# A change to a kernel

A Trainium2 kernel in raw Bass. Each change is traced through the code before it is run; then its result is given, and at the end why.

## The inputs

From the reference program:

~~~python
kernel_name = 'mk_adj_preln_d1_adj_r2_5b83a6'
_drawn_inputs = setup_inputs
def setup_inputs(seed: int=0):
    np.random.seed(seed)
    _w = jnp.asarray
    def _rec_inputs():
        import jax
        import jax.numpy as jnp
        _gk = jax.random.key(seed)
        x = 0.0001732 + 1 * jax.random.normal(jax.random.fold_in(_gk, 1), (5120, 64), jnp.float32)
        _a = jax.random.bernoulli(jax.random.fold_in(_gk, 2), 0.000390625, (5120, 5120))
        _af = _a.astype(jnp.float32)
        _af = _af * jax.random.uniform(jax.random.fold_in(_gk, 3), (5120, 5120), jnp.float32, 0.05, 0.02)
        adj = _af
        return (x, adj)
    x, adj = _rec_inputs()
    def _L0_gnn_setup():
        import jax, jax.numpy as jnp
        import numpy as np
        N_USERS = 2048
        N_ITEMS = 3072
        EMB = 64
        LN_EPS = 1e-05
        key = jax.random.key(seed)
        ks = jax.random.split(key, 10)
        N = N_USERS + N_ITEMS
        ego = jax.random.normal(ks[0], (N, EMB), jnp.float32)
        adj = (jax.random.uniform(ks[1], (N, N), jnp.float32) < 0.01).astype(jnp.float32) * 0.02
        xav = float(np.sqrt(6.0 / (EMB + EMB)))
        W_u = jax.random.uniform(ks[2], (EMB, EMB), jnp.float32, -xav, xav)
        W_i = jax.random.uniform(ks[3], (EMB, EMB), jnp.float32, -xav, xav)
        diag_u = jax.random.uniform(ks[4], (N_USERS,), jnp.float32, 0.99, 1.01)
        diag_i = jax.random.uniform(ks[5], (N_ITEMS,), jnp.float32, 0.99, 1.01)
        par_u = jax.random.uniform(ks[6], (2,), jnp.float32, 0.0, 0.99)
        par_i = jax.random.uniform(ks[7], (2,), jnp.float32, 0.0, 0.99)
        ln_gamma = jnp.ones((EMB,), jnp.float32)
        ln_beta = jnp.zeros((EMB,), jnp.float32)
        return {'ego_embeddings': ego, 'adj': adj, 'W_u': W_u, 'diag_u': diag_u, 'par_u': par_u, 'W_i': W_i, 'diag_i': diag_i, 'par_i': par_i, 'ln_gamma': ln_gamma, 'ln_beta': ln_beta}
    _L0_gnn_all = _L0_gnn_setup()
    _L0_gnn_in = {k: v for k, v in _L0_gnn_all.items() if k in ('W_u', 'diag_u', 'par_u', 'W_i', 'diag_i', 'par_i', 'ln_gamma', 'ln_beta')}
    del _L0_gnn_all
    return {'x': x, 'adj': adj, 'L0_gnn_W_u': _L0_gnn_in['W_u'], 'L0_gnn_diag_u': _L0_gnn_in['diag_u'], 'L0_gnn_par_u': _L0_gnn_in['par_u'], 'L0_gnn_W_i': _L0_gnn_in['W_i'], 'L0_gnn_diag_i': _L0_gnn_in['diag_i'], 'L0_gnn_par_i': _L0_gnn_in['par_i'], 'L0_gnn_ln_gamma': _L0_gnn_in['ln_gamma'], 'L0_gnn_ln_beta': _L0_gnn_in['ln_beta']}
def setup_inputs(seed=0):
    import zlib
    import numpy as np
    out = dict(_drawn_inputs(seed))
    spreads = {'L0_gnn_ln_gamma': (1.0, 0.2), 'L0_gnn_ln_beta': (0.0, 0.1)}
    factors = {'L0_gnn_diag_u': 8.0, 'L0_gnn_W_i': 4.257, 'L0_gnn_diag_i': 8.0}
    for name, (base, spread) in spreads.items():
        noise = np.random.default_rng([zlib.crc32(name.encode()), seed]).standard_normal(out[name].shape)
        drawn = base * np.exp(spread * noise) if base else spread * noise
        out[name] = jnp.asarray(drawn.astype(out[name].dtype))
    for name, factor in factors.items():
        out[name] = (out[name] * factor).astype(out[name].dtype)
    return out
~~~

## The kernel

This version passes the check below. Parts that the changes do not touch are left out, as marked.

~~~python
import numpy as np
import concourse.bass as bass
from concourse import mybir
from contextlib import ExitStack
FP32 = mybir.dt.float32
ALU = mybir.AluOpType
ACT = mybir.ActivationFunctionType
AX = mybir.AxisListType
P = 128
N = 5120
D = 64
USERS = 2048
EPS = 1e-5
TILES = N // P
USER_TILES = USERS // P
ITEM_TILES = TILES - USER_TILES
CHUNK = 8
CHUNKS = TILES // CHUNK
W = 256
KB = W // P
STRIPS = N // W
PAIRS = STRIPS // 2
WARM_UP = (10, 14, 6)
TURN = 16
Q = 32
QUADRANTS = P // Q
KQ = W // Q
ROWS4 = CHUNKS - 1
LAST = CHUNKS - 1
HALF = CHUNK // 2
COPIES = [(u, a) for a in range(QUADRANTS) for u in range(QUADRANTS)]
POOL_COPIES, ACT_COPIES = COPIES[0:6], COPIES[6:16]
def gnn_kernel(nc, x, adj, w_u, diag_u, par_u, w_i, diag_i, par_i, gamma, beta, out):
# ... lines 34 to 43 left out
    with ctx:
        def sb(name, shape):
            return ctx.enter_context(nc.sbuf_tensor(name, shape, FP32))
        def sem(name):
            return ctx.enter_context(nc.semaphore(name))
# ... lines 49 to 53 left out
        e_sb = sb("e_sb", [P, TILES, D])
        tT_hi = sb("tT_hi", [P, W])
        tT_sb = sb("tT_sb", [P, 2, W])
        tT_q = sb("tT_q", [P, 2, W])
        t_rep = sb("t_rep", [P, 2, KQ, D])
        ident = sb("ident", [P, P])
        center = sb("center", [P, P])
        center_gamma = sb("center_gamma", [P, P])
        vectors = sb("vectors", [P, 2 * D + 4])
        gamma_sb, beta_sb, par_sb = vectors[:, 0:D], vectors[:, D:2 * D], vectors[:, 2 * D:2 * D + 4]
        eps_sb = sb("eps_sb", [P, 1])
        zero_sb = sb("zero_sb", [P, 1])
        warm = sb("warm", [P, 1])
        var1 = sb("var1", [P, CHUNKS, CHUNK])
        std1 = sb("std1", [P, CHUNKS, CHUNK])
        first = at[:, 1, :, :, :, :].rearrange("p k h g n -> p (k h g n)")
        first_e = e_sb[:, :, :].rearrange("p r d -> p (r d)")
        last_ = a_in[:, 0:CHUNKS, :, :].rearrange("p s r m -> p (s r m)")
        def cut(base, at_, *shape):
            n = int(np.prod(shape))
            v = base[:, at_:at_ + n]
# ... lines 75 to 85 left out
        row0 = cut(first, at_, 2 * D + 4); at_ += 2 * D + 4
        ones = cut(first, at_, P); at_ += P
# ... lines 88 to 93 left out
        yT = cut(last_, at_, CHUNKS, 512); at_ += CHUNKS * 512
        sq1 = cut(last_, at_, CHUNKS, 512); at_ += CHUNKS * 512
        y_sb = cut(last_, at_, TILES, D); at_ += TILES * D
        assert at_ <= CHUNKS * CHUNK * W
        acc = ctx.enter_context(nc.psum_tensor("acc", [P, CHUNKS, 512], FP32))
        t_ps = ctx.enter_context(nc.psum_tensor("t_ps", [P, 2, 512], FP32))
        turn1 = ctx.enter_context(nc.psum_tensor("turn1", [P, 512], FP32))
        y_banks = {LAST: (t_ps[:, 0, :], t_ps[:, 1, :]), 0: (acc[:, 0, :], acc[:, 1, :]), 1: (acc[:, 2, :], acc[:, 3, :]),
                   2: (acc[:, LAST, :], turn1[:, :]), 3: (t_ps[:, 0, :], t_ps[:, 1, :])}
        turn = [turn1, t_ps[:, 1, :]]
        quarters = [acc[:, 0, :], acc[:, 1, :], turn1[:, :], acc[:, LAST, :]]
        x_landed = [sem(f"x_landed{c}") for c in range(CHUNKS)]
        diag_landed = sem("diag_landed")
        par_landed = sem("par_landed")
# ... lines 108 to 111 left out
        affine_spread = sem("affine_spread")
        affine_made = sem("affine_made")
        w_landed = sem("w_landed")
        a_landed = [sem(f"a_landed{s}") for s in range(2 * CHUNKS)]
        eps_made = sem("eps_made")
        ident_made = sem("ident_made")
        center_made = sem("center_made")
        center_gamma_made = sem("center_gamma_made")
        w2_zeroed = sem("w2_zeroed")
        pool_order = sem("pool_order")
        dve_order = sem("dve_order")
# ... lines 123 to 138 left out
        projected = [[sem(f"projected{b}_{c}") for c in range(CHUNKS)] for b in range(2)]
        turned = [[sem(f"turned{b}_{g}") for g in range(ROWS4)] for b in range(2)]
        last_moved = [sem(f"last_moved{b}") for b in range(2)]
        last_turned = [sem(f"last_turned{b}") for b in range(2)]
        tT_hi_copied = sem("tT_hi_copied")
        tT_made = sem("tT_made")
        tT_spread = sem("tT_spread")
        t_made = sem("t_made")
        applied = [sem(f"applied{b}") for b in range(2)]
        last_applied = [sem(f"last_applied{b}") for b in range(2)]
        rows4_final = sem("rows4_final")
        last_final = sem("last_final")
        yT_copied = sem("yT_copied")
        yT_last_copied = sem("yT_last_copied")
        y_centered = sem("y_centered")
        squared1 = sem("squared1")
        var1_made = sem("var1_made")
        std1_made = sem("std1_made")
        y_times_gamma = sem("y_times_gamma")
        y_scaled = sem("y_scaled")
        y_made = [sem(f"y_made{c}") for c in range(CHUNKS)]
        out_stored = sem("out_stored")
        ORDER = [LAST] + list(range(ROWS4))
        def by_half(t, c):
            return t[:, c * CHUNK:(c + 1) * CHUNK, :].rearrange("p (h r) d -> p r h d", h=2)
        def by_pair(t):
            return t.rearrange("p (r h d) -> p r h d", h=2, d=D)
        def quadrant_copy(b, u, a):
            src = a_in[u * Q:(u + 1) * Q, b * CHUNKS + LAST, :, :].rearrange("p r (k g i) -> p k r g i", k=KB,
                                                                          g=QUADRANTS)
            dst = moved[a * Q:(a + 1) * Q, b, :].rearrange("p (k r g i) -> p k r g i", k=KB, g=QUADRANTS, i=Q)
            return dst[:, :, :, u, :], src[:, :, :, a, :]
        def wait_move(engine, i, b, peeled):
            if not peeled:
                engine.wait_ge(last_turned[b], i * TURN)
            engine.wait_ge(a_landed[b * CHUNKS + LAST], (i + 1) * TURN)
        with nc.Block() as block:
            @block.sync
            def _(sp):
                for c in range(CHUNKS):
                    sp.dma_start(resid[:, c * CHUNK:(c + 1) * CHUNK, :], x_rows[c]).then_inc(x_landed[c], 16)
                sp.wait_ge(w2_zeroed, 2)
                for w2, w in ((w2_u, w_u), (w2_i, w_i)):
                    sp.dma_start(w2[0:D, 0:D], w).then_inc(w_landed, 16)
                    sp.dma_start(w2[D:P, D:P], w).then_inc(w_landed, 16)
                def load(b, c, column):
                    slot = b * CHUNKS + c
                    sp.dma_start(a_in[:, slot, :, :], adj_rows[c][:, :, bass.ds(column, W)])\
                        .then_inc(a_landed[slot], 16)
                for b in range(2):
                    for c in range(CHUNKS):
                        load(b, c, b * W)
                with sp.Fori(1, PAIRS) as i:
                    for b in range(2):
                        for c in range(CHUNKS):
                            sp.wait_ge(projected[b][c], i * TURN)
                            if c < ROWS4:
                                sp.wait_ge(turned[b][c], i * TURN)
                            else:
                                sp.wait_ge(last_moved[b], i * TURN)
                            load(b, c, (i * 2 + b) * W)
                for c in ORDER:
                    sp.wait_ge(y_made[c], 1)
                    sp.dma_start(out_rows[c], y_sb[:, c * CHUNK:(c + 1) * CHUNK, :]).then_inc(out_stored, 16)
                sp.wait_ge(out_stored, 16 * CHUNKS)
            @block.gpsimd
            def _(pool):
                gp = nc.gpsimd
                gp.memset(row0, 0.0).then_inc(row0_zeroed, 1)
                gp.memset(w2_u, 0.0).then_inc(w2_zeroed, 1)
                gp.memset(w2_i, 0.0).then_inc(w2_zeroed, 1)
                gp.memset(eps_sb[:, :], EPS).then_inc(eps_made, 1)
                gp.memset(ones, 1.0).then_inc(ones_made, 1)
                gp.memset(ident[:, :], 0.0).then_inc(pool_order, 1)
                gp.memset(center[:, :], 0.0).then_inc(pool_order, 1)
                gp.memset(zero_sb[:, :], 0.0).then_inc(pool_order, 1)
                pool.wait_ge(pool_order, 1)
                gp.affine_select(out=ident[:, :], in_=ident[:, :], compare_op=ALU.not_equal, fill=1.0,
                                 base=0, pattern=[[-1, P]], channel_multiplier=1).then_inc(ident_made, 1)
                pool.wait_ge(pool_order, 3)
                pool.wait_ge(ident_made, 1)
                gp.memset(center[0:D, 0:D], -1.0 / D).then_inc(pool_order, 1)
                gp.memset(center[D:P, D:P], -1.0 / D).then_inc(pool_order, 1)
                pool.wait_ge(pool_order, 5)
                gp.affine_select(out=center[:, :], in_=center[:, :], compare_op=ALU.not_equal, fill=1.0 - 1.0 / D,
                                 base=0, pattern=[[-1, P]], channel_multiplier=1).then_inc(center_made, 1)
                def move_last(i, b, peeled=False):
                    wait_move(pool, i, b, peeled)
                    for u, a in POOL_COPIES:
                        dst, src = quadrant_copy(b, u, a)
                        zero = zero_sb[u * Q:(u + 1) * Q, :].unsqueeze(2).unsqueeze(3).to_broadcast(
                            [Q, KB, CHUNK, Q])
                        gp.tensor_tensor(dst, src, zero, ALU.subtract).then_inc(last_moved[b], 1)
                def by_row(c, t, times):
                    rows = t[:, c * CHUNK:(c + 1) * CHUNK, :]
                    per_row = times[:, c * CHUNK:(c + 1) * CHUNK].unsqueeze(2).to_broadcast([P, CHUNK, D])
                    return gp.tensor_tensor(rows, rows, per_row, ALU.mult)
                def times_diag(c):
                    pool.wait_ge(relu_made, c + 1)
                    by_row(c, hd_sb, diag_sb).then_inc(hd_made, 1)
                def scale_e(c):
                    pool.wait_ge(e_summed, c + 1)
                    by_row(c, e_sb, std0).then_inc(e_made, 1)
                pool.wait_ge(diag_made, 2)
                for c in range(CHUNKS):
                    times_diag(c)
                for c in range(CHUNKS):
                    scale_e(c)
                for c in range(CHUNKS):
                    pool.wait_ge(h_relu, c + 1)
                    by_row(c, h_sb, std0).then_inc(h_made, 1)
                pool.wait_ge(center_made, 1)
                pool.wait_ge(h_made, CHUNKS)
                for c in range(CHUNKS):
                    r = resid[:, c * CHUNK:(c + 1) * CHUNK, :]
                    gp.tensor_tensor(r, r, h_sb[:, c * CHUNK:(c + 1) * CHUNK, :], ALU.add).then_inc(x_plus_h, 1)
                pool.wait_ge(x_plus_h, CHUNKS)
                move_last(0, 1, peeled=True)
                with pool.Fori(1, PAIRS) as i:
                    for b in range(2):
                        move_last(i, b)
                for b in range(2):
                    pool.wait_ge(last_moved[b], PAIRS * TURN)
                gp.tensor_tensor(center_gamma[:, :].rearrange("p (h d) -> p h d", h=2),
                                 center[:, :].rearrange("p (h d) -> p h d", h=2),
                                 gamma_sb[:, :].unsqueeze(1).to_broadcast([P, 2, D]), ALU.mult)\
                    .then_inc(center_gamma_made, 1)
                for n, c in enumerate(ORDER):
                    r = resid[:, c * CHUNK:(c + 1) * CHUNK, :]
                    gp.tensor_tensor(r, r, beta_sb[:, :].unsqueeze(1).to_broadcast([P, CHUNK, D]), ALU.add)\
                        .then_inc(resid_made, 1)
                pool.wait_ge(resid_made, CHUNKS)
                for n, c in enumerate(ORDER[:-1]):
                    y = y_sb[:, c * CHUNK:(c + 1) * CHUNK, :]
                    pool.wait_ge(y_scaled, n + 1)
                    gp.tensor_tensor(y, y, resid[:, c * CHUNK:(c + 1) * CHUNK, :], ALU.add)\
                        .then_inc(y_made[c], 1)
            @block.scalar
            def _(act):
# ... lines 278 to 288 left out
                def relu_x(c):
                    act.wait_ge(centered0, c + 1)
                    s.activation(hd_sb[:, c * CHUNK:(c + 1) * CHUNK, :].rearrange("p r d -> p (r d)"),
                                 h_sb[:, c * CHUNK:(c + 1) * CHUNK, :].rearrange("p r d -> p (r d)"),
                                 ACT.Relu).then_inc(relu_made, 1)
# ... lines 294 to 297 left out
                def square_x(c):
                    s.activation(sq0[:, c, :], h_sb[:, c * CHUNK:(c + 1) * CHUNK, :].rearrange("p r d -> p (r d)"),
                                 ACT.Square).then_inc(squared0, 1)
                def root_x(c):
                    act.wait_ge(var0_made, c + 1)
                    s.activation(std0[:, c * CHUNK:(c + 1) * CHUNK], var0[:, c * CHUNK:(c + 1) * CHUNK],
                                 ACT.Sqrt, scale=1.0 / D, bias=eps_sb[:, 0:1]).then_inc(std0_made, 1)
                def copy_hT(c):
                    act.wait_ge(h_transposed, c + 1)
                    if c >= 2:
                        act.wait_ge(hw_made, c - 1)
                    s.copy(hT_sb[:, c % 2, :], turn[c % 2][:, :]).then_inc(hT_copied, 1)
                def copy_affine():
                    act.wait_ge(affine_spread, 1)
                    s.copy(vectors[:, 0:2 * D], acc[:, LAST - 1, 0:2 * D]).then_inc(affine_made, 1)
                for c in range(CHUNKS):
                    relu_x(c)
                    square_x(c)
# ... lines 316 to 325 left out
                def move_last(i, b, peeled):
                    wait_move(act, i, b, peeled)
                    for u, a in ACT_COPIES:
                        dst, src = quadrant_copy(b, u, a)
                        s.copy(dst, src).then_inc(last_moved[b], 1)
                def copy_hi(i, b):
                    act.wait_ge(projected[b][LAST], (i + 1) * TURN)
                    s.copy(tT_hi[0:D, :], t_ps[D:P, b, 0:W]).then_inc(tT_hi_copied, 1)
                def spread(st):
                    act.wait_ge(tT_made, st + 1)
                    both = tT_sb[:, :, :].rearrange("p w n -> p (w n)")
                    for a in range(QUADRANTS):
                        for half in range(2):
                            s.copy(tT_q[a * Q:(a + 1) * Q, half, :],
                                   both[half * Q:(half + 1) * Q, a * Q:a * Q + W]).then_inc(tT_spread, 1)
                def copy_quarter(q):
                    act.wait_ge(last_moved[0], (q + 1) * TURN // 4)
                    s.copy(at_last[:, 0, q // 2, q % 2, :], quarters[q]).then_inc(last_turned[0], TURN // 4)
                def strip(i, b):
                    move_last(i, b, False)
                    copy_hi(i, b)
                    spread(i * 2 + b)
                copy_hi(0, 0)
                copy_quarter(0)
                copy_quarter(1)
                spread(0)
                copy_quarter(2)
                copy_quarter(3)
                move_last(0, 1, True)
                copy_hi(0, 1)
                spread(1)
                with act.Fori(1, PAIRS) as i:
                    for b in range(2):
                        strip(i, b)
                def copy_yT(n):
                    c = ORDER[n]
                    if c == LAST:
                        act.wait_ge(last_final, 2)
                        s.copy(yT[:, c, :], acc[:, c, :]).then_inc(yT_last_copied, 1)
                    else:
                        act.wait_ge(rows4_final, 2 * QUADRANTS)
                        if c < 2:
                            copy_quadrant(c)
                def copy_quadrant(a):
                    dst = yT[:, 0:ROWS4, :].rearrange("p g (r a i) -> p (g r) a i", a=QUADRANTS, i=Q)
                    s.copy(dst[:, :, a, :], acc[:, a, :].rearrange("p (r i) -> p r i", i=Q)).then_inc(yT_copied, 1)
                def square_y(n):
                    act.wait_ge(y_centered, n + 1)
                    s.activation(sq1[:, ORDER[n], :], y_banks[ORDER[n]][0], ACT.Square).then_inc(squared1, 1)
                def root_y(n):
                    c = ORDER[n]
                    act.wait_ge(var1_made, n + 1)
                    s.activation(std1[:, c, :], var1[:, c, :], ACT.Sqrt, scale=1.0 / D,
                                 bias=eps_sb[:, 0:1]).then_inc(std1_made, 1)
                copy_yT(0)
                square_y(0)
                root_y(0)
                copy_yT(1)
                copy_yT(2)
                for n in range(1, CHUNKS + 1):
                    for lag, step in enumerate((square_y, root_y)):
                        if 1 <= n - lag < CHUNKS:
                            step(n - lag)
            @block.vector
            def _(dve):
                v = nc.vector
                done = [0]
                def ordered(ins):
                    done[0] += 1
                    ins.then_inc(dve_order, 1)
                    dve.wait_ge(dve_order, done[0])
                def tiles(t, c):
                    return t[:, c * CHUNK:(c + 1) * CHUNK, :]
                def per_tile(t, c):
                    return t[:, c * CHUNK:(c + 1) * CHUNK].unsqueeze(2).to_broadcast([P, CHUNK, D])
# ... lines 401 to 434 left out
                def turn_chunk(i, b, g):
                    dve.wait_ge(a_landed[b * CHUNKS + g], (i + 1) * TURN)
                    for h in range(2):
                        src = a_in[:, b * CHUNKS + g, h * HALF:(h + 1) * HALF, :].rearrange("p r (k j) -> p r k j", j=Q)
                        dst = at[:, b, :, h, g, :].rearrange("p k (r i) -> p r k i", i=Q)
                        v.transpose(dst, src).then_inc(turned[b][g], TURN // 2)
                def turn_last(i, b):
                    dve.wait_ge(last_moved[b], (i + 1) * TURN)
                    dst = at_last[:, b, :, :, :].rearrange("p k h n -> p (k h n)")
                    v.transpose(dst, moved[:, b, :]).then_inc(last_turned[b], TURN)
                def add_halves(st, b):
                    dve.wait_ge(tT_hi_copied, st + 1)
                    def twice(t):
                        return t.unsqueeze(1).to_broadcast([D, 2, W])
                    v.tensor_tensor(tT_sb[0:D, :, :], twice(t_ps[0:D, b, 0:W]), twice(tT_hi[0:D, :]), ALU.add)\
                        .then_inc(tT_made, 1)
                def turn_t(st, b):
                    dve.wait_ge(tT_spread, (st + 1) * 2 * QUADRANTS)
                    src = tT_q[:, :, :].rearrange("p h (k j) -> p h k j", j=Q)
                    dst = t_rep[:, b, :, :].rearrange("p k (h d) -> p h k d", h=2)
                    v.transpose(dst, src).then_inc(t_made, 1)
                def strip(i, b):
                    dve.wait_ge(applied[b], i * TURN)
                    dve.wait_ge(last_applied[b], i * TURN)
                    turn_chunk(i, b, 0)
                    turn_chunk(i, b, 1)
                    turn_chunk(i, b, 2)
                    add_halves(i * 2 + b, b)
                    turn_chunk(i, b, 3)
                    turn_last(i, b)
                    turn_t(i * 2 + b, b)
                turn_chunk(0, 0, 0)
                turn_chunk(0, 0, 1)
                turn_chunk(0, 0, 2)
                add_halves(0, 0)
                turn_chunk(0, 0, 3)
                turn_t(0, 0)
                dve.wait_ge(x_plus_h, CHUNKS)
                for g in range(ROWS4):
                    turn_chunk(0, 1, g)
                turn_last(0, 1)
                add_halves(1, 1)
                turn_t(1, 1)
                with dve.Fori(1, PAIRS) as i:
                    for b in range(2):
                        strip(i, b)
                def copy_quadrant(a):
                    dve.wait_ge(rows4_final, 2 * QUADRANTS)
                    dst = yT[:, 0:ROWS4, :].rearrange("p g (r a i) -> p (g r) a i", a=QUADRANTS, i=Q)
                    v.tensor_copy(dst[:, :, a, :], acc[:, a, :].rearrange("p (r i) -> p r i", i=Q))\
                        .then_inc(yT_copied, 1)
                def var_y(n):
                    c = ORDER[n]
                    dve.wait_ge(squared1, n + 1)
                    v.reduce_sum(var1[:, c, :], sq1[:, c, :].rearrange("p (r d) -> p r d", d=D), AX.X)\
                        .then_inc(var1_made, 1)
                def scale_y(n):
                    c = ORDER[n]
                    dve.wait_ge(std1_made, n + 1)
                    ordered(v.reciprocal(std1[:, c, :], std1[:, c, :]))
                    dve.wait_ge(y_times_gamma, n + 1)
                    rstd = std1[:, c, :].rearrange("p (r h) -> p r h", h=2).unsqueeze(3).to_broadcast([P, HALF, 2, D])
                    ins = v.tensor_tensor(by_half(y_sb, c), by_pair(y_banks[c][1]), rstd, ALU.mult)
                    ins.then_inc(y_scaled, 1)
                    if n == CHUNKS - 1:
                        dve.wait_ge(y_scaled, CHUNKS)
                        dve.wait_ge(resid_made, n + 1)
                        v.tensor_tensor(tiles(y_sb, c), tiles(y_sb, c), tiles(resid, c), ALU.add)\
                            .then_inc(y_made[c], 1)
                var_y(0)
                scale_y(0)
                copy_quadrant(2)
                copy_quadrant(3)
                for n in range(1, CHUNKS + 1):
                    for lag, step in enumerate((var_y, scale_y)):
                        if 1 <= n - lag < CHUNKS:
                            step(n - lag)
            @block.tensor
            def _(pe):
                t = nc.tensor
                pe.wait_ge(ident_made, 1)
                def warm_up(times):
                    for _ in range(times):
                        t.transpose(t_ps[:, 0, 0:P], ident[:, :], ident[:, :])
                warm_up(WARM_UP[0])
                pe.wait_ge(ones_made, 1)
                pe.wait_ge(par_landed, 16 * 2)
                t.matmul(acc[:, LAST, 0:4], ones, row0[:, 2 * D:2 * D + 4], start=True, stop=True).then_inc(par_spread, 1)
                warm_up(WARM_UP[1])
                pe.wait_ge(affine_landed, 16 * 2)
                t.matmul(acc[:, LAST - 1, 0:2 * D], ones, row0[:, 0:2 * D], start=True, stop=True)\
                    .then_inc(affine_spread, 1)
                warm_up(WARM_UP[2])
                def turn_h(c):
                    pe.wait_ge(hd_made, c + 1)
                    if c >= 2:
                        pe.wait_ge(hT_copied, c - 1)
                    for j in range(CHUNK // 2):
                        pair = hd_sb[:, c * CHUNK + 2 * j:c * CHUNK + 2 * j + 2, :].rearrange("p r d -> p (r d)")
                        ins = t.transpose(turn[c % 2][:, j * P:(j + 1) * P], pair, ident[:, :])
                    ins.then_inc(h_transposed, 1)
                def times_w(c):
                    if c == 0:
# ... lines 538 to 544 left out
                def project_chunk(i, b, c):
                    slot = b * CHUNKS + c
                    pe.wait_ge(a_landed[slot], (i + 1) * TURN)
                    for r in range(CHUNK):
                        o = (r % 2) * D
                        ins = t.matmul(t_ps[o:o + D, b, 0:W], e_sb[:, c * CHUNK + r, :], a_in[:, slot, r, :],
                                       start=(c == 0 and r < 2), stop=(c == CHUNKS - 1 and r >= CHUNK - 2))
                        if r >= CHUNK - 2:
                            ins.then_inc(projected[b][c], TURN // 2)
                def project(i, b):
                    for c in range(CHUNKS):
                        project_chunk(i, b, c)
# ... lines 557 to 572 left out
                def apply_last(i, b, begin=False, end=False):
                    pe.wait_ge(last_turned[b], (i + 1) * TURN)
                    for kb in range(KB):
                        for h in range(2):
                            ins = t.matmul(acc[h * D:(h + 1) * D, LAST, :], t_rep[:, b, kb * QUADRANTS, :], at_last[:, b, kb, h, :],
                                           start=(begin and kb == 0), stop=(end and kb == KB - 1))
                            if kb == KB - 1:
                                if end:
                                    ins.then_inc(last_final, 1)
                                else:
                                    ins.then_inc(last_applied[b], TURN // 2)
                def apply(st, i, b, begin=False):
                    pe.wait_ge(t_made, st + 1)
                    apply_last(i, b, begin=begin)
                    apply_rows4(i, b, begin=begin)
# ... lines 588 to 591 left out
                for c in range(CHUNKS):
                    pe.wait_ge(e_made, c + 1)
                    project_chunk(0, 0, c)
                for q in range(4):
                    for r in range(HALF):
                        ins = t.transpose(quarters[q][:, r * P:(r + 1) * P],
                                          a_in[:, LAST, (q % 2) * HALF + r, (q // 2) * P:(q // 2 + 1) * P], ident[:, :])
                    ins.then_inc(last_moved[0], TURN // 4)
                project_chunk(0, 1, 0)
                project_chunk(0, 1, 1)
                pe.wait_ge(t_made, 1)
                apply_rows4(0, 0, begin=True)
                apply_last(0, 0, begin=True)
                for c in range(2, CHUNKS):
                    project_chunk(0, 1, c)
                for c in range(CHUNKS - 1):
                    project_chunk(1, 0, c)
                apply(1, 0, 1)
                project_chunk(1, 0, LAST)
                with pe.Fori(1, PAIRS - 1) as i:
                    project(i, 1)
                    apply(i * 2, i, 0)
                    project(i + 1, 0)
                    apply(i * 2 + 1, i, 1)
                project(PAIRS - 1, 1)
                apply(STRIPS - 2, PAIRS - 1, 0)
                def center_y(n):
                    c = ORDER[n]
                    for r in range(HALF):
                        ins = t.matmul(y_banks[c][0][:, r * P:(r + 1) * P], yT[:, c, r * P:(r + 1) * P], center[:, :],
                                       start=True, stop=True)
                    ins.then_inc(y_centered, 1)
                def gamma_y(n):
                    c = ORDER[n]
                    for r in range(HALF):
                        ins = t.matmul(y_banks[c][1][:, r * P:(r + 1) * P], yT[:, c, r * P:(r + 1) * P],
                                       center_gamma[:, :], start=True, stop=True)
                    ins.then_inc(y_times_gamma, 1)
                def finish_last():
                    pe.wait_ge(yT_last_copied, 1)
                    center_y(0)
                    gamma_y(0)
                pe.wait_ge(t_made, STRIPS)
                pe.wait_ge(center_made, 1)
                pe.wait_ge(center_gamma_made, 1)
                apply_last(PAIRS - 1, 1, end=True)
                apply_rows4(PAIRS - 1, 1, end=True, between=finish_last)
                pe.wait_ge(yT_copied, QUADRANTS)
                for n in range(1, CHUNKS + 1):
                    if n < CHUNKS:
                        if n == CHUNKS - 1:
                            pe.wait_ge(y_scaled, 1)
                        center_y(n)
                    if n > 1:
                        gamma_y(n - 1)
_INS = ['x', 'adj', 'L0_gnn_W_u', 'L0_gnn_diag_u', 'L0_gnn_par_u', 'L0_gnn_W_i', 'L0_gnn_diag_i', 'L0_gnn_par_i',
        'L0_gnn_ln_gamma', 'L0_gnn_ln_beta']
def kernel(**inputs):
    import numpy as _np
    import concourse.bacc as _bacc
    from concourse import mybir as _mybir
    from concourse.bass_utils import run_bass_kernel_spmd as _run
    nc = _bacc.Bacc("TRN2", target_bir_lowering=False, num_devices=1)
    arrays, args = {}, []
    for name in _INS:
        a = _np.ascontiguousarray(inputs[name])
        arrays[f"in_{name}_dram"] = a
        args.append(nc.dram_tensor(f"in_{name}_dram", a.shape, _mybir.dt.from_np(a.dtype), kind="ExternalInput").ap())
    out = nc.dram_tensor("out_0_dram", (N, D), _mybir.dt.float32, kind="ExternalOutput").ap()
    gnn_kernel(nc, *args, out)
    r = _run(nc, [arrays], core_ids=[0])
    return r.results[0]["out_0_dram"]
~~~

## The check

Each version is built for the chip and then run in the instruction-level simulator with its race detector on. The run must end, and the outputs must be finite and agree with the reference within bounds. A version can fail by a data race, a semaphore race, a deadlock, NaN or inf, wrong values, a read of memory that it has not written, or a refusal by the build. The simulator fills memory that was never written with NaN and refuses most reads of bytes that still belong to an earlier tile.

## Change 1, to the kernel above

~~~diff
--- before.py
+++ after.py
@@ -57,10 +57,10 @@
         tT_q = sb("tT_q", [P, 2, W])
         t_rep = sb("t_rep", [P, 2, KQ, D])
         ident = sb("ident", [P, P])
-        center = sb("center", [P, P])
-        center_gamma = sb("center_gamma", [P, P])
-        vectors = sb("vectors", [P, 2 * D + 4])
-        gamma_sb, beta_sb, par_sb = vectors[:, 0:D], vectors[:, D:2 * D], vectors[:, 2 * D:2 * D + 4]
+        center = sb("center", [P, D])
+        halves = sb("halves", [P, 2])
+        vectors = sb("vectors", [P, D + 8])
+        beta_sb, gamma_sb, par_sb = vectors[:, 0:D], vectors[:, D:D + 1], vectors[:, D + 4:D + 8]
         eps_sb = sb("eps_sb", [P, 1])
         zero_sb = sb("zero_sb", [P, 1])
         warm = sb("warm", [P, 1])
@@ -98,8 +98,10 @@
         acc = ctx.enter_context(nc.psum_tensor("acc", [P, CHUNKS, 512], FP32))
         t_ps = ctx.enter_context(nc.psum_tensor("t_ps", [P, 2, 512], FP32))
         turn1 = ctx.enter_context(nc.psum_tensor("turn1", [P, 512], FP32))
-        y_banks = {LAST: (t_ps[:, 0, :], t_ps[:, 1, :]), 0: (acc[:, 0, :], acc[:, 1, :]), 1: (acc[:, 2, :], acc[:, 3, :]),
-                   2: (acc[:, LAST, :], turn1[:, :]), 3: (t_ps[:, 0, :], t_ps[:, 1, :])}
+        y_banks = {LAST: (t_ps[:, 0, :], t_ps[:, 1, :]), 0: (turn1[:, :], t_ps[:, 1, :]),
+                   1: (acc[:, LAST, :], acc[:, 1, :]), 2: (t_ps[:, 0, :], acc[:, 2, :]),
+                   3: (acc[:, 0, :], acc[:, 3, :])}
+        centered_banks = [acc[:, 2, :], turn1[:, :]]
         turn = [turn1, t_ps[:, 1, :]]
         quarters = [acc[:, 0, :], acc[:, 1, :], turn1[:, :], acc[:, LAST, :]]
         x_landed = [sem(f"x_landed{c}") for c in range(CHUNKS)]
@@ -116,7 +118,7 @@
         eps_made = sem("eps_made")
         ident_made = sem("ident_made")
         center_made = sem("center_made")
-        center_gamma_made = sem("center_gamma_made")
+        halves_made = sem("halves_made")
         w2_zeroed = sem("w2_zeroed")
         pool_order = sem("pool_order")
         dve_order = sem("dve_order")
@@ -141,7 +143,10 @@
         last_moved = [sem(f"last_moved{b}") for b in range(2)]
         last_turned = [sem(f"last_turned{b}") for b in range(2)]
         tT_hi_copied = sem("tT_hi_copied")
+        tT_centered = sem("tT_centered")
         tT_made = sem("tT_made")
+        e_mean = sem("e_mean")
+        e_centered = sem("e_centered")
         tT_spread = sem("tT_spread")
         t_made = sem("t_made")
         applied = [sem(f"applied{b}") for b in range(2)]
@@ -150,11 +155,11 @@
         last_final = sem("last_final")
         yT_copied = sem("yT_copied")
         yT_last_copied = sem("yT_last_copied")
-        y_centered = sem("y_centered")
         squared1 = sem("squared1")
+        last_squared1 = sem("last_squared1")
         var1_made = sem("var1_made")
         std1_made = sem("std1_made")
-        y_times_gamma = sem("y_times_gamma")
+        y_turned = sem("y_turned")
         y_scaled = sem("y_scaled")
         y_made = [sem(f"y_made{c}") for c in range(CHUNKS)]
         out_stored = sem("out_stored")
@@ -168,6 +173,8 @@
                                                                           g=QUADRANTS)
             dst = moved[a * Q:(a + 1) * Q, b, :].rearrange("p (k r g i) -> p k r g i", k=KB, g=QUADRANTS, i=Q)
             return dst[:, :, :, u, :], src[:, :, :, a, :]
+        def of_bank(t, a):
+            return t[:, 0:ROWS4, :].rearrange("p g (r a i) -> p (g r) a i", a=QUADRANTS, i=Q)[:, :, a, :]
         def wait_move(engine, i, b, peeled):
             if not peeled:
                 engine.wait_ge(last_turned[b], i * TURN)
@@ -210,18 +217,20 @@
                 gp.memset(eps_sb[:, :], EPS).then_inc(eps_made, 1)
                 gp.memset(ones, 1.0).then_inc(ones_made, 1)
                 gp.memset(ident[:, :], 0.0).then_inc(pool_order, 1)
-                gp.memset(center[:, :], 0.0).then_inc(pool_order, 1)
+                gp.memset(center[:, :], -1.0 / D).then_inc(pool_order, 1)
                 gp.memset(zero_sb[:, :], 0.0).then_inc(pool_order, 1)
+                gp.memset(halves[:, :], 0.0).then_inc(pool_order, 1)
                 pool.wait_ge(pool_order, 1)
                 gp.affine_select(out=ident[:, :], in_=ident[:, :], compare_op=ALU.not_equal, fill=1.0,
                                  base=0, pattern=[[-1, P]], channel_multiplier=1).then_inc(ident_made, 1)
-                pool.wait_ge(pool_order, 3)
-                pool.wait_ge(ident_made, 1)
-                gp.memset(center[0:D, 0:D], -1.0 / D).then_inc(pool_order, 1)
-                gp.memset(center[D:P, D:P], -1.0 / D).then_inc(pool_order, 1)
-                pool.wait_ge(pool_order, 5)
-                gp.affine_select(out=center[:, :], in_=center[:, :], compare_op=ALU.not_equal, fill=1.0 - 1.0 / D,
-                                 base=0, pattern=[[-1, P]], channel_multiplier=1).then_inc(center_made, 1)
+                pool.wait_ge(pool_order, 4)
+                for h in range(2):
+                    gp.affine_select(out=center[:, :], in_=center[:, :], compare_op=ALU.not_equal, fill=1.0 - 1.0 / D,
+                                     base=-h * D, pattern=[[-1, D]], channel_multiplier=1).then_inc(center_made, 1)
+                    pool.wait_ge(center_made, h + 1)
+                for h in range(2):
+                    gp.memset(halves[h * D:(h + 1) * D, h:h + 1], 1.0).then_inc(halves_made, 1)
+                pool.wait_ge(halves_made, 2)
                 def move_last(i, b, peeled=False):
                     wait_move(pool, i, b, peeled)
                     for u, a in POOL_COPIES:
@@ -247,7 +256,6 @@
                 for c in range(CHUNKS):
                     pool.wait_ge(h_relu, c + 1)
                     by_row(c, h_sb, std0).then_inc(h_made, 1)
-                pool.wait_ge(center_made, 1)
                 pool.wait_ge(h_made, CHUNKS)
                 for c in range(CHUNKS):
                     r = resid[:, c * CHUNK:(c + 1) * CHUNK, :]
@@ -259,10 +267,6 @@
                         move_last(i, b)
                 for b in range(2):
                     pool.wait_ge(last_moved[b], PAIRS * TURN)
-                gp.tensor_tensor(center_gamma[:, :].rearrange("p (h d) -> p h d", h=2),
-                                 center[:, :].rearrange("p (h d) -> p h d", h=2),
-                                 gamma_sb[:, :].unsqueeze(1).to_broadcast([P, 2, D]), ALU.mult)\
-                    .then_inc(center_gamma_made, 1)
                 for n, c in enumerate(ORDER):
                     r = resid[:, c * CHUNK:(c + 1) * CHUNK, :]
                     gp.tensor_tensor(r, r, beta_sb[:, :].unsqueeze(1).to_broadcast([P, CHUNK, D]), ALU.add)\
@@ -308,8 +312,8 @@
                         act.wait_ge(hw_made, c - 1)
                     s.copy(hT_sb[:, c % 2, :], turn[c % 2][:, :]).then_inc(hT_copied, 1)
                 def copy_affine():
-                    act.wait_ge(affine_spread, 1)
-                    s.copy(vectors[:, 0:2 * D], acc[:, LAST - 1, 0:2 * D]).then_inc(affine_made, 1)
+                    act.wait_ge(affine_spread, 3)
+                    s.copy(vectors[:, 0:D + 4], acc[:, LAST - 1, 0:D + 4]).then_inc(affine_made, 1)
                 for c in range(CHUNKS):
                     relu_x(c)
                     square_x(c)
@@ -331,9 +335,16 @@
                 def copy_hi(i, b):
                     act.wait_ge(projected[b][LAST], (i + 1) * TURN)
                     s.copy(tT_hi[0:D, :], t_ps[D:P, b, 0:W]).then_inc(tT_hi_copied, 1)
+                def copy_whole(st):
+                    act.wait_ge(projected[st][LAST], TURN)
+                    s.copy(tT_hi[:, :], t_ps[:, st, 0:W]).then_inc(tT_hi_copied, 1)
+                def spread_centered(st):
+                    act.wait_ge(tT_centered, 2 * (st + 1))
+                    spread_rows(centered_banks[st])
                 def spread(st):
-                    act.wait_ge(tT_made, st + 1)
-                    both = tT_sb[:, :, :].rearrange("p w n -> p (w n)")
+                    act.wait_ge(tT_made, st - 1)
+                    spread_rows(tT_sb[:, :, :].rearrange("p w n -> p (w n)"))
+                def spread_rows(both):
                     for a in range(QUADRANTS):
                         for half in range(2):
                             s.copy(tT_q[a * Q:(a + 1) * Q, half, :],
@@ -345,47 +356,39 @@
                     move_last(i, b, False)
                     copy_hi(i, b)
                     spread(i * 2 + b)
-                copy_hi(0, 0)
+                copy_whole(0)
                 copy_quarter(0)
-                copy_quarter(1)
-                spread(0)
-                copy_quarter(2)
-                copy_quarter(3)
+                spread_centered(0)
+                for q in range(1, 4):
+                    copy_quarter(q)
                 move_last(0, 1, True)
-                copy_hi(0, 1)
-                spread(1)
+                copy_whole(1)
+                spread_centered(1)
                 with act.Fori(1, PAIRS) as i:
                     for b in range(2):
                         strip(i, b)
-                def copy_yT(n):
-                    c = ORDER[n]
-                    if c == LAST:
-                        act.wait_ge(last_final, 2)
-                        s.copy(yT[:, c, :], acc[:, c, :]).then_inc(yT_last_copied, 1)
-                    else:
+                def by_gamma(dst, src):
+                    return s.activation(dst, src, ACT.Copy, scale=gamma_sb)
+                def square_bank(a):
+                    if a == 0:
                         act.wait_ge(rows4_final, 2 * QUADRANTS)
-                        if c < 2:
-                            copy_quadrant(c)
-                def copy_quadrant(a):
-                    dst = yT[:, 0:ROWS4, :].rearrange("p g (r a i) -> p (g r) a i", a=QUADRANTS, i=Q)
-                    s.copy(dst[:, :, a, :], acc[:, a, :].rearrange("p (r i) -> p r i", i=Q)).then_inc(yT_copied, 1)
-                def square_y(n):
-                    act.wait_ge(y_centered, n + 1)
-                    s.activation(sq1[:, ORDER[n], :], y_banks[ORDER[n]][0], ACT.Square).then_inc(squared1, 1)
+                    if a == 2:
+                        act.wait_ge(yT_copied, 2)
+                    s.activation(of_bank(sq1, a), acc[:, a, :].rearrange("p (r i) -> p r i", i=Q), ACT.Square)\
+                        .then_inc(squared1, 1)
                 def root_y(n):
                     c = ORDER[n]
                     act.wait_ge(var1_made, n + 1)
-                    s.activation(std1[:, c, :], var1[:, c, :], ACT.Sqrt, scale=1.0 / D,
+                    s.activation(std1[:, c, :], y_banks[c][1][:, 0:CHUNK], ACT.Sqrt, scale=1.0 / D,
                                  bias=eps_sb[:, 0:1]).then_inc(std1_made, 1)
-                copy_yT(0)
-                square_y(0)
+                act.wait_ge(last_final, 2)
+                s.activation(sq1[:, LAST, :], acc[:, LAST, :], ACT.Square).then_inc(last_squared1, 1)
+                by_gamma(yT[:, LAST, :], acc[:, LAST, :]).then_inc(yT_last_copied, 1)
                 root_y(0)
-                copy_yT(1)
-                copy_yT(2)
-                for n in range(1, CHUNKS + 1):
-                    for lag, step in enumerate((square_y, root_y)):
-                        if 1 <= n - lag < CHUNKS:
-                            step(n - lag)
+                for a in range(QUADRANTS):
+                    square_bank(a)
+                for n in range(1, CHUNKS):
+                    root_y(n)
             @block.vector
             def _(dve):
                 v = nc.vector
@@ -453,6 +456,13 @@
                     src = tT_q[:, :, :].rearrange("p h (k j) -> p h k j", j=Q)
                     dst = t_rep[:, b, :, :].rearrange("p k (h d) -> p h k d", h=2)
                     v.transpose(dst, src).then_inc(t_made, 1)
+                def center_e(c):
+                    dve.wait_ge(projected[1][c], TURN)
+                    v.reduce_sum(var1[:, c, :], tiles(e_sb, c), AX.X).then_inc(e_mean, 1)
+                    dve.wait_ge(e_mean, c + 1)
+                    v.scalar_tensor_tensor(out=tiles(e_sb, c), in0=var1[:, c, :].unsqueeze(2).to_broadcast([P, CHUNK, D]),
+                                           scalar=-1.0 / D, in1=tiles(e_sb, c), op0=ALU.mult, op1=ALU.add)\
+                        .then_inc(e_centered, 1)
                 def strip(i, b):
                     dve.wait_ge(applied[b], i * TURN)
                     dve.wait_ge(last_applied[b], i * TURN)
@@ -466,49 +476,42 @@
                 turn_chunk(0, 0, 0)
                 turn_chunk(0, 0, 1)
                 turn_chunk(0, 0, 2)
-                add_halves(0, 0)
                 turn_chunk(0, 0, 3)
                 turn_t(0, 0)
                 dve.wait_ge(x_plus_h, CHUNKS)
                 for g in range(ROWS4):
                     turn_chunk(0, 1, g)
+                for c in range(CHUNKS):
+                    center_e(c)
                 turn_last(0, 1)
-                add_halves(1, 1)
                 turn_t(1, 1)
                 with dve.Fori(1, PAIRS) as i:
                     for b in range(2):
                         strip(i, b)
-                def copy_quadrant(a):
-                    dve.wait_ge(rows4_final, 2 * QUADRANTS)
-                    dst = yT[:, 0:ROWS4, :].rearrange("p g (r a i) -> p (g r) a i", a=QUADRANTS, i=Q)
-                    v.tensor_copy(dst[:, :, a, :], acc[:, a, :].rearrange("p (r i) -> p r i", i=Q))\
+                def copy_bank(a):
+                    if a == 2:
+                        dve.wait_ge(rows4_final, 2 * QUADRANTS)
+                    if a < 2:
+                        dve.wait_ge(squared1, a + 1)
+                    v.tensor_scalar(of_bank(yT, a), acc[:, a, :].rearrange("p (r i) -> p r i", i=Q), gamma_sb, None, ALU.mult)\
                         .then_inc(yT_copied, 1)
-                def var_y(n):
-                    c = ORDER[n]
-                    dve.wait_ge(squared1, n + 1)
-                    v.reduce_sum(var1[:, c, :], sq1[:, c, :].rearrange("p (r d) -> p r d", d=D), AX.X)\
-                        .then_inc(var1_made, 1)
                 def scale_y(n):
                     c = ORDER[n]
                     dve.wait_ge(std1_made, n + 1)
                     ordered(v.reciprocal(std1[:, c, :], std1[:, c, :]))
-                    dve.wait_ge(y_times_gamma, n + 1)
+                    dve.wait_ge(y_turned, n + 1)
                     rstd = std1[:, c, :].rearrange("p (r h) -> p r h", h=2).unsqueeze(3).to_broadcast([P, HALF, 2, D])
-                    ins = v.tensor_tensor(by_half(y_sb, c), by_pair(y_banks[c][1]), rstd, ALU.mult)
-                    ins.then_inc(y_scaled, 1)
+                    v.tensor_tensor(by_half(y_sb, c), by_pair(y_banks[c][0]), rstd, ALU.mult).then_inc(y_scaled, 1)
                     if n == CHUNKS - 1:
                         dve.wait_ge(y_scaled, CHUNKS)
                         dve.wait_ge(resid_made, n + 1)
                         v.tensor_tensor(tiles(y_sb, c), tiles(y_sb, c), tiles(resid, c), ALU.add)\
                             .then_inc(y_made[c], 1)
-                var_y(0)
                 scale_y(0)
-                copy_quadrant(2)
-                copy_quadrant(3)
-                for n in range(1, CHUNKS + 1):
-                    for lag, step in enumerate((var_y, scale_y)):
-                        if 1 <= n - lag < CHUNKS:
-                            step(n - lag)
+                for a in (2, 3, 0, 1):
+                    copy_bank(a)
+                for n in range(1, CHUNKS):
+                    scale_y(n)
             @block.tensor
             def _(pe):
                 t = nc.tensor
@@ -522,8 +525,10 @@
                 t.matmul(acc[:, LAST, 0:4], ones, row0[:, 2 * D:2 * D + 4], start=True, stop=True).then_inc(par_spread, 1)
                 warm_up(WARM_UP[1])
                 pe.wait_ge(affine_landed, 16 * 2)
-                t.matmul(acc[:, LAST - 1, 0:2 * D], ones, row0[:, 0:2 * D], start=True, stop=True)\
-                    .then_inc(affine_spread, 1)
+                t.matmul(acc[:, LAST - 1, 0:D], ones, row0[:, D:2 * D], start=True, stop=True).then_inc(affine_spread, 1)
+                for h in range(2):
+                    t.matmul(acc[h * D:(h + 1) * D, LAST - 1, D:D + 4], row0[:, 0:D], ones[:, 0:4], start=True, stop=True)\
+                        .then_inc(affine_spread, 1)
                 warm_up(WARM_UP[2])
                 def turn_h(c):
                     pe.wait_ge(hd_made, c + 1)
@@ -592,7 +597,15 @@
                 for c in range(CHUNKS):
                     pe.wait_ge(e_made, c + 1)
                     project_chunk(0, 0, c)
+                def center_t(st):
+                    pe.wait_ge(tT_hi_copied, st + 1)
+                    for n in range(2):
+                        t.matmul(centered_banks[st][0:D, n * W:(n + 1) * W], center[:, :], tT_hi[:, :], start=True, stop=True)\
+                            .then_inc(tT_centered, 1)
                 for q in range(4):
+                    if q == 1:
+                        pe.wait_ge(center_made, 2)
+                        center_t(0)
                     for r in range(HALF):
                         ins = t.transpose(quarters[q][:, r * P:(r + 1) * P],
                                           a_in[:, LAST, (q % 2) * HALF + r, (q // 2) * P:(q // 2 + 1) * P], ident[:, :])
@@ -605,8 +618,12 @@
                 for c in range(2, CHUNKS):
                     project_chunk(0, 1, c)
                 for c in range(CHUNKS - 1):
+                    pe.wait_ge(e_centered, c + 1)
                     project_chunk(1, 0, c)
+                    if c == 0:
+                        center_t(1)
                 apply(1, 0, 1)
+                pe.wait_ge(e_centered, CHUNKS)
                 project_chunk(1, 0, LAST)
                 with pe.Fori(1, PAIRS - 1) as i:
                     project(i, 1)
@@ -615,35 +632,33 @@
                     apply(i * 2 + 1, i, 1)
                 project(PAIRS - 1, 1)
                 apply(STRIPS - 2, PAIRS - 1, 0)
-                def center_y(n):
+                def var_y(n):
                     c = ORDER[n]
                     for r in range(HALF):
-                        ins = t.matmul(y_banks[c][0][:, r * P:(r + 1) * P], yT[:, c, r * P:(r + 1) * P], center[:, :],
+                        ins = t.matmul(y_banks[c][1][:, 2 * r:2 * r + 2], sq1[:, c, r * P:(r + 1) * P], halves[:, :],
                                        start=True, stop=True)
-                    ins.then_inc(y_centered, 1)
-                def gamma_y(n):
+                    ins.then_inc(var1_made, 1)
+                def turn_y(n):
                     c = ORDER[n]
                     for r in range(HALF):
-                        ins = t.matmul(y_banks[c][1][:, r * P:(r + 1) * P], yT[:, c, r * P:(r + 1) * P],
-                                       center_gamma[:, :], start=True, stop=True)
-                    ins.then_inc(y_times_gamma, 1)
+                        ins = t.transpose(y_banks[c][0][:, r * P:(r + 1) * P], yT[:, c, r * P:(r + 1) * P], ident[:, :])
+                    ins.then_inc(y_turned, 1)
                 def finish_last():
+                    pe.wait_ge(last_squared1, 1)
+                    var_y(0)
                     pe.wait_ge(yT_last_copied, 1)
-                    center_y(0)
-                    gamma_y(0)
+                    turn_y(0)
                 pe.wait_ge(t_made, STRIPS)
-                pe.wait_ge(center_made, 1)
-                pe.wait_ge(center_gamma_made, 1)
+                pe.wait_ge(halves_made, 2)
                 apply_last(PAIRS - 1, 1, end=True)
                 apply_rows4(PAIRS - 1, 1, end=True, between=finish_last)
-                pe.wait_ge(yT_copied, QUADRANTS)
-                for n in range(1, CHUNKS + 1):
-                    if n < CHUNKS:
-                        if n == CHUNKS - 1:
-                            pe.wait_ge(y_scaled, 1)
-                        center_y(n)
-                    if n > 1:
-                        gamma_y(n - 1)
+                pe.wait_ge(squared1, QUADRANTS)
+                pe.wait_ge(y_scaled, 1)
+                for n in range(1, CHUNKS):
+                    var_y(n)
+                    if n == 1:
+                        pe.wait_ge(yT_copied, QUADRANTS)
+                    turn_y(n)
 _INS = ['x', 'adj', 'L0_gnn_W_u', 'L0_gnn_diag_u', 'L0_gnn_par_u', 'L0_gnn_W_i', 'L0_gnn_diag_i', 'L0_gnn_par_i',
         'L0_gnn_ln_gamma', 'L0_gnn_ln_beta']
 def kernel(**inputs):
~~~

### Trace

1. The diff in order:
   - `center` becomes [P, D]; `center_gamma` goes; `halves` [P, 2] is new; `vectors` becomes D+8 wide with beta at 0:D, gamma as a column at D, par at D+4.
   - `y_banks` is redrawn; `centered_banks` = acc bank 2 and `turn1`.
   - Semaphores: `halves_made`, `tT_centered`, `e_mean`, `e_centered`, `last_squared1`, `y_turned` are new; `center_gamma_made`, `y_centered`, `y_times_gamma` go.
   - `of_bank` is new; Pool builds `center` and `halves` and drops the gamma product.
   - ACT: `copy_affine` waits for 3; `copy_whole`, `spread_centered`, `square_bank`, `by_gamma` are new; `root_y` reads PSUM.
   - DVE: `center_e` and `copy_bank` are new; two `add_halves` calls and `var_y` go.
   - PE: gamma-column matmuls, `center_t`, waits on `e_centered`, and a new tail with `var_y` and `turn_y`.

2. Constants: TILES 40, CHUNKS 5, ROWS4 4, LAST 4, STRIPS 20, PAIRS 10, TURN 16. PSUM holds 5+2+1 = 8 banks, as before. SBUF shrinks.

3. Are `center` and `halves` right? The memset fills -1/D. The select value is `-h*D + p - d`, zero at p = d + 64h, filled with 1-1/D; in the other half the predicate never meets zero. The memset is covered by `pool_order` 4 (ident, center, zero, halves), and each select is followed by a wait for `center_made`. The two one-fills of `halves` follow the same wait for 4. Partition starts are 0 and 64. Correct.

4. Are the affine values all written? `row0[:, D:2 * D]` against `ones` spreads beta over all partitions into columns 0:64 of acc bank 3. `row0[:, 0:D]` as stationary against `ones[:, 0:4]` gives gamma[d] at partition d, then at 64+d, columns 64:68. The later starts clear bits, not data, as the Trainium skill's PSUM page states. Three increments meet `wait_ge(affine_spread, 3)`, and the copy reads exactly 0:68. `gamma_sb` is column 64. `par_sb` at 68:72 is disjoint; its writer is in left-out lines and uses that name.

5. Does the algebra hold? `center_t` forms center.T @ tT_hi over 128 partitions: the sum of the halves minus its mean over d, twice, at columns 0:256 and 256:512. `spread_rows` reads partitions half*32 and columns a*32 to a*32+256, the same 512-wide form as `tT_sb`. For strips 2 to 19, `center_e` subtracts sum/64 from each row of e, so t is centered already. Applying adj keeps every row of y centered over d, hence the mean of y squared is the variance. Gamma may then be multiplied per partition before the transpose. This matches the old result up to rounding.

6. Can `center_e(c)` overwrite e while PE still reads it? It waits `projected[1][c]` at 16: both last matmuls of chunk (0,1,c), 8 each. MATMULs complete in order, as the Trainium skill's TensorE page says, so chunk (0,0,c) is finished too. `project_chunk(1, 0, c)` waits `e_centered` c+1, and LAST waits 5. Strip 1 thus sees plain e everywhere and is centered by `center_t(1)`; strip 2 sees centered e everywhere. The reduce feeding the subtraction is fenced by `e_mean`. Pool's writes of e reach DVE through `e_made`, PE and `projected`.

7. Is there a cycle at start-up? PE runs quarter 0, then `center_t(0)` needs `tT_hi_copied` 1, which ACT gives after `projected[0][4]`. ACT copies quarter 0 (posted), then awaits `tT_centered` 2, which PE posts before quarter 1. `tT_spread` reaches 8, DVE `turn_t` gives `t_made` 1. PE passes apply and runs chunks (0,1,2..4). DVE reaches `center_e` after its turns; e_centered goes to 5 without needing PE's later work. PE projects (1,0,0); its load needs `projected[0][0]` and `turned[0][0]` at 16, both there. `center_t(1)` needs `tT_hi_copied` 2 from ACT after `move_last(0, 1, True)`, which needs only the landed slot. DVE's `turn_last(0, 1)` needs 6+10 = 16, then `tT_spread` 16. No cycle.

8. Do reused buffers hold still?
   - `tT_hi`: `copy_whole(1)` follows ACT's wait for `tT_centered` 2; `copy_hi` of strip 2 follows the wait for 4.
   - `tT_q`: strip 1's spread follows `tT_centered` 4, and PE reached `center_t(1)` only after `t_made` 1, so `turn_t(0)` has read.
   - acc bank 2: its spread reads end before `t_made` 1, which PE awaits before `apply_rows4(begin=True)`. Earlier users feeding e have finished, since PE awaited `e_made` 5.
   - `turn1`: quarter 2 was copied before `last_turned[0]` 16, awaited in `apply_last(0, 0)`, ahead of `center_t(1)`.
   - `t_ps` bank 0: read by `copy_whole(0)` before `tT_hi_copied` 1. Bank 1: PE awaits `t_made` 2 before project(1, 1).

9. Do the loop counts agree? At st=2, copy_hi makes `tT_hi_copied` 3 and `add_halves` waits 3. It makes `tT_made` 1 and `spread` waits st-1 = 1. At st=10, 11 and 9. At st=19, 20 and 18. All consistent.

10. The tail begins with `last_final` 2. ACT writes `sq1` and `yT` for LAST, which are cut from the view of a_in slots 0 to 4. PE issued that apply after `t_made` 20, which follows all DVE turns and, through `last_moved`, the moves; projections precede it on PE. The slots are idle. `var_y(0)` goes to t_ps bank 1, `turn_y(0)` to bank 0; both were last read before `t_made` 20. `between` needs only ACT work released by `last_final`, so it cannot block. The body of `apply_rows4` is left out.

11. Do ACT and DVE meet in one bank? ACT squares 0, 1, while DVE copies 2, 3. DVE takes 0 after `squared1` 1 and 1 after 2. ACT takes 2 after `yT_copied` 2, hence after banks 2 and 3 are done; its work on 2, 3 faces DVE on 0, 1. `of_bank` gives [P,16,32] on both sides, and together the four fill chunks 0 to 3.

12. Tail PE banks:
    - n=1: variance to t_ps 1, whose reader `root_y(0)` precedes `y_scaled` 1; turn to `turn1` after `yT_copied` 4.
    - n=2: acc 1 and acc 4, read already.
    - n=3: acc 2 and t_ps 0, the latter read before `y_scaled` 1.
    - n=4: acc 3 and acc 0.

    All eight are distinct, so no later matmul enters a bank being read. Only n=1's variance precedes the `yT_copied` wait, and it avoids acc.

13. Shapes and operands: columns 2r+h of the variance match `"p (r h)"` in `scale_y`; the transpose gives (r, h, d) as `by_pair` wants. `root_y` reads 8 written columns. Per-partition scale on an ACT copy is a [P,1] operand, which the ScalarE page describes as usual. DVE instructions take one PSUM input each. Gamma was written by ACT early in its queue, and many cross-engine chains separate it from use.

14. Ranking: no fault was found. The riskiest new access is the in-place centering of `e_sb` under PE's projection, closed by `dve.wait_ge(projected[1][c], TURN)` and `pe.wait_ge(e_centered, c + 1)`. Next is the ACT/DVE sharing of acc banks, closed by `squared1` and `yT_copied`. The remaining doubt is the left-out code; the forecast is a pass.

Verdict before the run: it passes the check (chance of passing: 86 in 100).

### Result

The version failed with a data race.

~~~text
PsumBankConflict: PSUM bank conflict (core 0): PE WRITE(acc) and the earlier Activation READ(acc) both use PSUM bank 1, partitions 0-31, and nothing orders them: the earlier instruction is Activation instruction #44 and engine PE is only synchronized with Activation instructions through #43.
Prior Instruction I-358 : ACT TensorCopy out=[dt.float32@at_last_set+512:[[4096, 128], [1, 512]]] in=[dt.float32@acc_set+512:[[2560, 128], [1, 512]]]  update:S[last_turned0]+=4
Current Instruction I-876 :  PE Matmult out=[dt.float32@acc_set+512:[[2560, 64], [1, 512]]] in=[dt.float32@at_set+524288:[[16384, 32], [1, 512]], dt.float32@t_rep_set+33216:[[1024, 32], [1, 64]]] start_tensor_calc=True stop_tensor_calc=False tile_size=(32, 64) tile_position=(32, 0) 
~~~

## Trying a fix

The earlier side, ACT #44, copies acc bank 1 into `at_last` at offset 512 and adds 4 to `last_turned0`: it is `copy_quarter(1)`. The current side is a PE matmul of `apply_rows4(0, 0, begin=True)` into bank 1. PE knows ACT only through `t_made` 1, which rests on `tT_spread` 8, so through #43. Before the change `copy_quarter(1)` stood ahead of `spread(0)`; the new `for q in range(1, 4):` puts it after `spread_centered(0)`, outside that chain. Quarter 0 still precedes the spread. Quarters 2 and 3 lie in `turn1` and bank LAST, covered by the wait for 16 in `apply_last`. PE needs the first two quarters' increments, 4 + 4 = 8, before `apply_rows4`. A wait there keeps the new ACT order; moving the copy back would also do.

~~~diff
--- before.py
+++ after.py
@@ -614,4 +614,5 @@
                 project_chunk(0, 1, 1)
                 pe.wait_ge(t_made, 1)
+                pe.wait_ge(last_turned[0], TURN // 2)
                 apply_rows4(0, 0, begin=True)
                 apply_last(0, 0, begin=True)
~~~

`last_turned[0]` reaches 8 when ACT has copied quarters 0 and 1, and the later quarters' increments follow in ACT's order. ACT needs only `last_moved[0]` 8 for quarter 1, which PE posts earlier, so no cycle arises. `centered_banks[0]` stays covered by `t_made` 1, and `turn1` by the wait for 16. The remaining risk is a second fault later, in the loop or the new tail, whose banks and counts recount cleanly. Chance of passing: 86 in 100.

The patched version passed the check.

The run confirms that the added wait for 8 removes the conflict, with no second fault showing; the patched version was not run on a chip. It cures the fault by the missing order and keeps the change whole. It gives up only PE's freedom to begin `apply_rows4(0, 0, begin=True)` before quarter 1 is copied.

The forecast's "ACT needs only `last_moved[0]` 8 for quarter 1" is false: `spread_centered(0)` comes first and needs `tT_centered` 2, which PE has also posted by then.

## Why change 1 failed

The deciding rule is in the Trainium skill's PSUM page and the message: accesses by two engines to one bank and quadrant need an order between them. Before the change that order came from ACT's queue: both early quarter copies stood ahead of the spread whose count DVE awaits for `t_made`.

The page gives error 1004 and wrong reads on trn2; here PE could also overwrite the transposed data before it is copied.

The trace in hindsight. Step 8 went wrong by omission. It followed `tT_hi`, `tT_q`, acc bank 2, `turn1` (quarter 2) and `t_ps`, but never took `quarters[1]` to its next writer. Step 7 noted that ACT copies quarter 0 and then awaits `tT_centered`, yet tested that order only for a cycle. No step asked whether `t_made` 1 still released every bank that `apply_rows4` begins.

The copy, its bank, its move in the diff and PE's order `pe.wait_ge(t_made, 1)`, `apply_rows4`, `apply_last` were all printed. The body of `apply_rows4` is left out: the message shows its write to bank 1, and the tail's reads of `acc[:, a, :]` suggest that it fills banks 0 to 3. Listing the four quarter banks against the first later writer gives acc bank 0 covered by `t_made`, bank 1 not, and `turn1` and acc bank 4 covered by `last_turned[0]`.

Step 14's "no fault was found" falls with this.

To carry over. When a change moves accesses to PSUM, reads or writes, past the operation whose semaphore another engine waits for, list each bank and quadrant accessed after it and find what now orders that access before the other engine's next access there.
